# A change to a kernel

A Trainium2 kernel in Tile for eight cores. Each change is traced through the code before it is run; then its result is given, and at the end why.

## The inputs

From the reference program:

~~~python
kernel_name = 'mk_adj_resnorm_d2_adj_r2_95c6bc'
_drawn_inputs = setup_float32
def setup_float32(seed: int=0):
    np.random.seed(seed)
    _w = jnp.asarray
    def _rec_inputs():
        import jax
        import jax.numpy as jnp
        _gk = jax.random.key(0)
        x = -0.0002928 + 1 * jax.random.normal(jax.random.fold_in(_gk, 1), (2048, 512), jnp.float32)
        _a = jax.random.bernoulli(jax.random.fold_in(_gk, 2), 0.00390625, (2048, 2048))
        _a = jnp.logical_or(_a, jnp.swapaxes(_a, -1, -2))
        _a = jnp.logical_or(_a, jnp.eye(2048, dtype=bool))
        _af = _a.astype(jnp.float32)
        adj = _af
        return (x, adj)
    x, adj = _rec_inputs()
    def _L0_gnn_setup():
        import jax, jax.numpy as jnp
        import numpy as np
        N = 2048
        D_IN = 512
        H = 16
        DH = D_IN // H
        ALPHA = 0.2
        MASK_VAL = -65500.0
        key = jax.random.key(0)
        ks = jax.random.split(key, 7)
        x = jax.random.normal(ks[0], (N, D_IN), dtype=jnp.float32)
        adj = jax.random.randint(ks[1], (N, N), 0, 2).astype(jnp.float32)
        s = 1.0 / np.sqrt(D_IN)
        W_seq = jax.random.normal(ks[2], (D_IN, D_IN), dtype=jnp.float32) * s
        a1 = jax.random.normal(ks[3], (DH,), dtype=jnp.float32) / np.sqrt(DH)
        a2 = jax.random.normal(ks[4], (DH,), dtype=jnp.float32) / np.sqrt(DH)
        W_out = jax.random.normal(ks[5], (D_IN, D_IN), dtype=jnp.float32) * s
        b_out = jax.random.normal(ks[6], (D_IN,), dtype=jnp.float32) * 0.01
        return {'x': x, 'adj': adj, 'W_seq': W_seq, 'a1': a1, 'a2': a2, 'W_out': W_out, 'b_out': b_out}
    _L0_gnn_all = _L0_gnn_setup()
    _L0_gnn_in = {k: v for k, v in _L0_gnn_all.items() if k in ('W_seq', 'a1', 'a2', 'W_out', 'b_out')}
    del _L0_gnn_all
    def _L1_gnn_setup():
        import jax, jax.numpy as jnp
        import numpy as np
        N = 4096
        D = 512
        def adjacent_mat(adj):
            adj = adj + jnp.eye(adj.shape[0], dtype=adj.dtype)
            deg = jnp.sum(adj, axis=1)
            dinv = jnp.where(deg > 0, deg ** (-0.5), 0.0).astype(adj.dtype)
            return dinv[:, None] * adj * dinv[None, :]
        key = jax.random.key(0)
        k1, k2 = jax.random.split(key)
        x = jax.random.normal(k1, (N, D), dtype=jnp.float32)
        Coefficient2 = 1e-08 * jnp.ones((N, N), dtype=jnp.float32)
        A = jax.random.uniform(k2, (N, N), dtype=jnp.float32)
        return {'x': x, 'Coefficient2': Coefficient2, 'A': A}
    _L1_gnn_all = _L1_gnn_setup()
    _L1_gnn_in = {k: v for k, v in _L1_gnn_all.items() if k in ()}
    del _L1_gnn_all
    return {'x': x, 'adj': adj, 'L0_gnn_W_seq': _L0_gnn_in['W_seq'], 'L0_gnn_a1': _L0_gnn_in['a1'], 'L0_gnn_a2': _L0_gnn_in['a2'], 'L0_gnn_W_out': _L0_gnn_in['W_out'], 'L0_gnn_b_out': _L0_gnn_in['b_out']}
def setup_float32(seed=0):
    import zlib
    import numpy as np
    out = dict(_drawn_inputs(seed))
    spreads = {}
    factors = {}
    for name, (base, spread) in spreads.items():
        noise = np.random.default_rng([zlib.crc32(name.encode()), seed]).standard_normal(out[name].shape)
        drawn = base * np.exp(spread * noise) if base else spread * noise
        out[name] = jnp.asarray(drawn.astype(out[name].dtype))
    for name, factor in factors.items():
        out[name] = (out[name] * factor).astype(out[name].dtype)
    return out
def setup_inputs():
    return {k: jnp.asarray(v).astype(jnp.bfloat16) for k, v in setup_float32(0).items()}
~~~

## The kernel

This version passes the check below.

~~~python
from concourse import mybir
import concourse.bass as bass
from concourse.masks import make_identity
from concourse.replica_groups import get_cc_xor_peer_info
A = mybir.AluOpType
AF = mybir.ActivationFunctionType
BF = mybir.dt.bfloat16
F32 = mybir.dt.float32
AX = mybir.AxisListType
N, D, H, DH = 2048, 512, 16, 32
NI = 256
CLAMP = 40.0
GMAX = 2.0 ** 46
LIMIT = 40.0
VW = H * (DH + 1)
VS = VW + 2
VR = VS + 2 * H
PATTERN = ("CBAA", "CBDB")
BIG = 2.0 ** 100
HALVES = (slice(0, 256), slice(256, 512))
def input_shard_spec():
    return {"x": (("core_a", "core_b", "hbm"), None)}
def kernel(tc, ins, outs):
    nc = tc.nc
    x, adj, W, a1, a2, Wo, bo = (ins[k] for k in (
        "x", "adj", "L0_gnn_W_seq", "L0_gnn_a1", "L0_gnn_a2", "L0_gnn_W_out", "L0_gnn_b_out"))
    out = outs[0]
    with (
        tc.sbuf_pool(name="const", bufs=1) as cp,
        tc.sbuf_pool(name="big", bufs=1) as bp,
        tc.sbuf_pool(name="work", bufs=2) as wp,
        tc.sbuf_pool(name="relu", bufs=3) as rp,
        tc.sbuf_pool(name="R", bufs=6) as Rp,
        tc.sbuf_pool(name="exact", bufs=1) as xp,
        tc.psum_pool(name="pu", bufs=6) as pu,
        tc.psum_pool(name="pacc", bufs=1) as pacc,
    ):
        pm = pu
        Wt = bp.tile([128, 4, 512], BF, name="Wt")
        ab = cp.tile([128, 2, DH], BF, name="ab")
        nc.scalar.dma_start(out=ab[:, 0, :], in_=a1[:].partition_broadcast(128))
        nc.scalar.dma_start(out=ab[:, 1, :], in_=a2[:].partition_broadcast(128))
        nc.sync.dma_start(out=Wt[:], in_=W[:, :].rearrange("(t p) f -> p t f", p=128))
        xI = bp.tile([128, 2, 512], BF, name="xI")
        nc.sync.dma_start(out=xI[:], in_=x[:, :].rearrange("(t p) f -> p t f", p=128))
        pid = nc.sync.partition_id()
        arow = bp.tile([128, 2, N], BF, name="arow")
        for t in range(2):
            nc.sync.dma_start(out=arow[:, t, :], in_=adj[bass.ds(pid * NI + t * 128, 128), :])
        U16 = mybir.dt.uint16
        GT = bp.tile([128, 8, NI], BF, name="GT")
        V = bp.tile([128, 2, 8, VR], U16, name="V")
        Z = bp.tile([128, 2, 8, 512], BF, name="Z")
        Y = bp.tile([128, 2, 8, 512], BF, name="Y")
        O = [bp.tile([128, 2, 8, 256], BF, name=f"O{t}") for t in range(2)]
        ET = mybir.EngineType
        ENGS = {ET.PE, ET.DVE, ET.Activation, ET.Pool}
        with tc.collective(replica_groups=[list(range(8))], shared_outs=[GT[:], V[:], Z[:], Y[:], O[0][:], O[1][:]], sems=17) as cc:
            sm = cc.sems
            adjT = bp.tile([128, 16, NI], BF, name="adjT")
            warms = []
            SumT = bp.tile([128, 16, NI], BF, name="SumT")
            acl = bp.tile([128, 16, NI], BF, name="acl")
            def warm(n, out=None, rhs=None):
                if out is None:
                    warms.append(pm.tile([128, 512], F32, tag="m", name=f"warm{len(warms)}"))
                    out = warms[-1][:]
                if rhs is None:
                    rhs = zeros[:, 0:out.shape[1]]
                for _ in range(n):
                    nc.tensor.matmul(out, lhsT=zeros[:, 0:128], rhs=rhs, start=True, stop=True)
            def adj_block(t, tt, eng):
                pt = pm.tile([128, 8, 128], BF, tag="m", name=f"at{t}{tt}")
                for c in range(8):
                    nc.tensor.transpose(pt[:, c, :], arow[:, t, (2 * c + tt) * 128:(2 * c + tt + 1) * 128], ident[:])
                dst = adjT[:].rearrange("p (c two) i -> p two c i", two=2)[:, tt, :, t * 128:(t + 1) * 128]
                return eng(dst, pt[:])
            def sums(j4, eng):
                d = eng.tensor_tensor(out=SumT[:, 4 * j4:4 * j4 + 4, :], in0=acl[:, 4 * j4:4 * j4 + 4, :], in1=adjT[:, 4 * j4:4 * j4 + 4, :], op=A.add)
                tc.add_manual_dep(d.ins, last.ins.name, mybir.DependencyInfo(mybir.DependencyClass.Sync, mybir.DependencyReason.DATA), reason="after the attention")
            sched = tc.manual_schedule(engines=ENGS)
            sched.__enter__()
            Wa = cp.tile([128, 4, 2, 128], BF, name="Wa")
            zeros = cp.tile([128, 512], BF, name="zeros")
            nc.vector.memset(zeros[:], 0.0)
            warm(7)
            nc.vector.memset(Wa[:], 0.0)
            ident = cp.tile([128, 128], BF, name="ident")
            make_identity(nc, ident[:])
            id32 = cp.tile([128, 128], F32, name="id32")
            ones_bf = cp.tile([128, 128], BF, name="ones_bf")
            nc.vector.memset(ones_bf[:], 1.0)
            eps = cp.tile([128, 1], F32, name="eps")
            nc.vector.memset(eps[:], 1e-5)
            mhalf = cp.tile([128, 2], F32, name="mhalf")
            nc.vector.memset(mhalf[:], -0.5)
            degs = cp.tile([128, 2, 2], F32, name="degs")
            nc.vector.memset(degs[:], 1.0)
            epsd = cp.tile([128, 2], F32, name="epsd")
            Wl = cp.tile([128, 4, 2, H], BF, name="Wl")
            ohs = cp.tile([128, DH], F32, name="ohs")
            nc.vector.tensor_reduce(out=ohs[:], in_=ident[:].rearrange("p (r c) -> p c r", r=4), axis=AX.X, op=A.add)
            neg4 = cp.tile([128, 1], F32, name="neg4")
            nc.vector.tensor_scalar(out=neg4[:], in0=ohs[:, 4:5], scalar1=-1.0, scalar2=None, op0=A.mult)
            nc.vector.memset(neg4[32:64, :], 0.0)
            ohq = cp.tile([128, 4], F32, name="ohq")
            nc.vector.tensor_reduce(out=ohq[:], in_=ident[:].rearrange("p (q c) -> p q c", q=4), axis=AX.X, op=A.add)
            acol = cp.tile([128, 2], F32, name="acol")
            apr = cp.tile([128, 2, DH], F32, name="apr")
            nc.vector.tensor_tensor(out=apr[:], in0=ab[:], in1=ohs[:].unsqueeze(1).to_broadcast([128, 2, DH]), op=A.mult)
            nc.vector.tensor_reduce(out=acol[:], in_=apr[:], axis=AX.X, op=A.add)
            blk = cp.tile([128, 2, 4], BF, name="blk")
            for a in range(2):
                nc.vector.tensor_scalar(out=blk[:, a, :], in0=ohq[:], scalar1=acol[:, a:a + 1], scalar2=None, op0=A.mult)
            WT = bp.tile([128, 4, 512], BF, name="WT")
            for f in range(4):
                pt = pm.tile([128, 512], BF, tag="m", name=f"WTp{f}")
                for k in range(4):
                    nc.tensor.transpose(pt[:, k * 128:(k + 1) * 128], Wt[:, k, f * 128:(f + 1) * 128], ident[:])
                (nc.scalar.copy if f % 2 else nc.vector.tensor_copy)(WT[:, f, :], pt[:])
            xT = bp.tile([128, 4, NI], BF, name="xT")
            for kk in range(2):
                pt = pm.tile([128, 2, 256], BF, tag="m", name=f"xTp{kk}")
                for k in range(2):
                    for t in range(2):
                        nc.tensor.transpose(pt[:, k, t * 128:(t + 1) * 128], xI[:, t, (2 * kk + k) * 128:(2 * kk + k + 1) * 128], ident[:])
                (nc.scalar.copy if kk else nc.vector.tensor_copy)(xT[:, 2 * kk:2 * kk + 2, :], pt[:])
            wa = pm.tile([128, 4, 4, 2, 4], F32, tag="m", name="wa")
            for k in range(4):
                for f in range(4):
                    nc.tensor.matmul(wa[:, k, f].rearrange("p a q -> p (a q)"), lhsT=WT[:, f, k * 128:(k + 1) * 128],
                                     rhs=blk[:].rearrange("p a q -> p (a q)"), start=True, stop=True)
            Wh = Wa[:].rearrange("p k a (r c) -> p k a r c", c=32)[:, :, :, :, 0:4]
            nc.vector.tensor_copy(Wh[:, :, 1], wa[:, :, :, 1, :])
            nc.scalar.copy(Wh[:, :, 0], wa[:, :, :, 0, :])
            for a in (1, 0):
                nc.vector.tensor_tensor(out=Wl[:, :, a, :].rearrange("p k (r q) -> p k r q", q=4), in0=wa[:, :, :, a, :], in1=Wh[:, :, a], op=A.subtract)
            Vown = bp.tile([128, 2, VR], U16, name="Vown")
            nc.gpsimd.memset(Vown[:, :, VW:VS].bitcast(BF), 1.0)
            s1 = cp.tile([128, 2, H], F32, name="s1")
            s2c = cp.tile([128, 2, H], F32, name="s2c")
            Fih = cp.tile([128, 2, H], F32, name="Fih")
            GTown = bp.tile([128, NI], BF, name="GTown")
            CT = bp.tile([128, NI], BF, name="CT")
            def padded(a, dst):
                pt = pm.tile([128, NI], F32, tag="m", name=f"pad{a}")
                for k in range(4):
                    nc.tensor.matmul(pt[:], lhsT=Wa[:, k, a, :], rhs=xT[:, k, :], start=(k == 0), stop=(k == 3))
                nc.scalar.activation(dst, pt[:], AF.Exp, scale=0.8)
                nc.vector.tensor_scalar(out=dst, in0=dst, scalar1=GMAX, scalar2=1.0 / GMAX, op0=A.min, op1=A.max)
            def scores(a):
                scp = pm.tile([128, 2, H], F32, tag="m", name=f"scp{a}")
                for t in range(2):
                    o = scp[:, t, :]
                    for k in range(4):
                        lhsT = xT[:, k, t * 128:(t + 1) * 128]
                        nc.tensor.matmul(o.rearrange("p (r q) -> p r q", q=4), lhsT=lhsT,
                                         rhs=Wa[:, k, a, :].rearrange("p (r c) -> p r c", c=32)[:, :, 0:4], start=(k == 0), stop=False)
                        nc.tensor.matmul(o, lhsT=lhsT, rhs=Wl[:, k, a, :], start=False, stop=(k == 3))
                return scp
            def seq(t):
                ps = pm.tile([128, 512], F32, tag="m", name=f"seq{t}")
                for k in range(4):
                    nc.tensor.matmul(ps[:], lhsT=xT[:, k, t * 128:(t + 1) * 128], rhs=Wt[:, k, :], start=(k == 0), stop=(k == 3))
                Vh = Vown[:, t, 0:VW].bitcast(BF).rearrange("p (h d) -> p h d", h=H)
                nc.scalar.copy(Vh[:, :, DH], Fih[:, t, :])
                nc.vector.tensor_tensor(out=Vh[:, :, 0:DH], in0=ps[:].rearrange("p (h d) -> p h d", h=H),
                                        in1=Fih[:, t, :].unsqueeze(2).to_broadcast([128, H, DH]), op=A.mult)
                cc.remote_dma_broadcast_einops(V[:, t], Vown[:, t], remote_sem=sm[1 + t], repeat="R p f -> S p R f")
            off_edge = bp.tile([128, 2, 2, 4, 128], BF, name="off_edge")
            for t in range(2):
                for tt in range(2):
                    nc.gpsimd.tensor_scalar(out=off_edge[:, t, tt], in0=arow[:, t, :].rearrange("p (c two tt i) -> p c two tt i", two=2, tt=2, i=128)[:, :, 1, tt, :],
                                            scalar1=BIG, scalar2=-BIG, op0=A.mult, op1=A.add)
            padded(1, GTown[:])
            cc.remote_dma_broadcast_einops(GT[:], GTown[:], remote_sem=sm[0], repeat="R p f -> S p R f")
            s2p = scores(1)
            nc.vector.tensor_scalar(out=s2c[:], in0=s2p[:], scalar1=CLAMP, scalar2=-CLAMP, op0=A.min, op1=A.max)
            nc.scalar.activation(Fih[:], s2c[:], AF.Exp, scale=0.2)
            nc.vector.tensor_copy(Vown[:, :, VS:].bitcast(F32), s2p[:])
            padded(0, CT[:])
            s1p = scores(0)
            nc.scalar.copy(s1[:], s1p[:])
            nc.vector.tensor_reduce(out=Vown[:, :, VW + 1].bitcast(BF), in_=s1p[:], axis=AX.X, op=A.max, apply_absolute_value=True)
            seq(0)
            rhsA = bp.tile([128, 4, NI], BF, name="rhsA")
            for q in range(4):
                nc.vector.tensor_scalar(out=rhsA[:, q, :], in0=CT[:], scalar1=ohs[:, q:q + 1], scalar2=neg4[:], op0=A.mult, op1=A.add)
            adj_block(0, 0, nc.scalar.copy)
            seq(1)
            adj_block(0, 1, nc.vector.tensor_copy)
            cc.wait_inc(sm[0], 16, acquire=[GT[:]])
            for t in range(2):
                cc.wait_inc(sm[1 + t], 16, acquire=[V[:, t]])
            nc.scalar.copy(id32[:], ident[:])
            Wot = bp.tile([128, 4, 512], BF, name="Wot")
            nbz = cp.tile([128, 1], F32, name="nbz")
            brow = cp.tile([1, 512], BF, name="brow")
            x1 = bp.tile([128, 2, 512], BF, name="x1")
            zown = bp.tile([128, 2, 512], BF, name="zown")
            dz = bp.tile([128, 2, 512], F32, name="dz")
            yown = bp.tile([128, 2, 512], BF, name="yown")
            oown = [bp.tile([128, 512], BF, name=f"oown{t}") for t in range(2)]
            steps = [(t, j) for t in range(2) for j in range(16)]
            accs, Rs, rls, banks = {}, {}, {}, {}
            hns = {}
            def vh(tt, c, h):
                return V[:, tt, c, 0:VW].bitcast(BF)[:, h * 33:h * 33 + 33]
            def rank(s, rows=range(4)):
                t, j = steps[s]
                tt, c = divmod(j, 8)
                kinds = PATTERN[s % len(PATTERN)]
                if s not in banks:
                    banks[s] = [pu.tile([128, 512], F32, tag="m", name=f"u{s}_{r}") for r in range(4)]
                for r in rows:
                    nc.tensor.matmul(banks[s][r][:].rearrange("p (q i) -> p q i", q=4),
                                     lhsT=GT[32 * r:32 * r + 32, c, tt * 128:(tt + 1) * 128],
                                     rhs=rhsA[32 * r:32 * r + 32, :, t * 128:(t + 1) * 128], start=True, stop=(kinds[r] != "D"))
                for r in rows:
                    if kinds[r] == "D":
                        nc.tensor.matmul(banks[s][r][:].rearrange("p (q i) -> p q i", q=4), lhsT=off_edge[:, t, tt, c // 2, :],
                                         rhs=ident[:].unsqueeze(1).to_broadcast([128, 4, 128]), start=False, stop=True)
            def mask_of(s):
                t, j = steps[s]
                tt, c = divmod(j, 8)
                return adjT[:, 2 * c + tt, t * 128:(t + 1) * 128]
            def mask4(s, n=4):
                return mask_of(s).unsqueeze(1).to_broadcast([128, n, 128])
            def slot(s, r):
                tiles = Rs[s]
                return tiles[r][:] if r < 2 else tiles[2][:, 4 * (r - 2):4 * (r - 2) + 4, :]
            def weights(s):
                kinds = PATTERN[s % len(PATTERN)]
                Rs[s] = [Rp.tile([128, 4, 128], BF, tag="R0", name=f"R{s}_0"), Rp.tile([128, 4, 128], BF, tag="R1", name=f"R{s}_1"),
                         Rp.tile([128, 8, 128], BF, tag="R2", name=f"R{s}_2")]
                r0 = rp.tile([128, 4, 128], BF, tag="r0", name=f"rl{s}_0")
                r2 = rp.tile([128, 8, 128], BF, tag="r2", name=f"rl{s}_2")
                rls[s] = [r0[:], None, r2[:, 0:4, :], r2[:, 4:8, :], r2]
                for r in range(4):
                    uv = banks[s][r][:].rearrange("p (q i) -> p q i", q=4)
                    if kinds[r] == "B":
                        last = nc.vector.scalar_tensor_tensor(out=slot(s, r), in0=uv, scalar=1.0 if r == 1 else 0.0, in1=mask4(s), op0=A.max, op1=A.mult)
                    else:
                        nc.scalar.activation(slot(s, r) if kinds[r] == "D" else rls[s][r], uv, AF.Relu)
                        if (s, r) == (19, 0):
                            evac(0)
                        if kinds[r] == "C":
                            nc.gpsimd.tensor_tensor(out=slot(s, r), in0=rls[s][r], in1=mask4(s), op=A.mult)
                return last
            def masks(s):
                kinds = PATTERN[s % len(PATTERN)]
                if kinds[2:] == "AA":
                    return nc.vector.tensor_tensor(out=Rs[s][2][:], in0=rls[s][4][:], in1=mask4(s, 8), op=A.mult)
                for r in range(4):
                    if kinds[r] == "A":
                        nc.vector.tensor_tensor(out=slot(s, r), in0=rls[s][r], in1=mask4(s), op=A.mult)
            def two_banks(name):
                return [pacc.tile([128, 512], F32, tag=f"acc{b}", name=f"{name}_{b}") for b in range(2)]
            def new_acc(t):
                if t not in accs:
                    accs[t] = two_banks(f"acc{t}")
                return accs[t]
            def attend(s):
                t, j = steps[s]
                tt, c = divmod(j, 8)
                acc = new_acc(t)
                for k, w in ((0, 132), (1, 265)):
                    nc.tensor.matmul(acc[k][:, 0:w], lhsT=mask_of(s), rhs=V[:, tt, c, k * 264:k * 264 + w].bitcast(BF),
                                     start=(j == 0), stop=False)
                if t == 0 and 4 <= j:
                    for i in range(4 * (j - 4), 4 * (j - 4) + 4):
                        src, half = ((adjT, 1), (acl, 0), (acl, 1))[i // 16]
                        nc.tensor.matmul(acc[0][:, 264 + half:265 + half], lhsT=src[:, i % 16, half * 128:(half + 1) * 128], rhs=ones_bf[:, 0:1],
                                         start=False, stop=False)
                order = (2, 0, 1, 3) if s == 31 else (1, 2, 3, 0)
                for h in [4 * b + q for b in order for q in range(4)]:
                    k, hh = divmod(h, 8)
                    nc.tensor.matmul(acc[k][:, hh * 33:hh * 33 + 33], lhsT=slot(s, h // 4)[:, h % 4, :],
                                     rhs=vh(tt, c, h),
                                     start=False, stop=(j == 15 and h in (15, 7 if s == 31 else 3)))
            dinv = cp.tile([128, 2], F32, name="dinv")
            hdinv = cp.tile([128, 2], F32, name="hdinv")
            deg = cp.tile([128, 2], F32, name="deg")
            gpos = cp.tile([128, 2], F32, name="gpos")
            def degrees():
                nc.scalar.activation(deg[:], accs_sb[0][:, 0, 264:266], AF.Copy, bias=1.0, scale=0.5)
                nc.scalar.activation(deg[:, 0:1], accs_sb[0][:, 1, 264:265], AF.Identity, bias=deg[:, 0:1], scale=0.5)
            def degrees2():
                nc.vector.tensor_scalar(out=gpos[:], in0=deg[:], scalar1=0.0, scalar2=None, op0=A.is_gt)
                nc.vector.tensor_scalar(out=deg[:], in0=deg[:], scalar1=1e-30, scalar2=None, op0=A.max)
                nc.gpsimd.tensor_tensor(out=dinv[:], in0=deg[:], in1=mhalf[:], op=A.pow)
            def degrees3():
                nc.vector.tensor_scalar(out=degs[:, :, 0], in0=gpos[:], scalar1=-1e30, scalar2=1e30, op0=A.mult, op1=A.add)
                nc.vector.tensor_tensor(out=degs[:, :, 0], in0=degs[:, :, 0], in1=deg[:], op=A.max)
                nc.vector.tensor_scalar(out=epsd[:], in0=degs[:, :, 0], scalar1=1e-5, scalar2=None, op0=A.mult)
                nc.vector.tensor_tensor(out=dinv[:], in0=dinv[:], in1=gpos[:], op=A.mult)
                nc.vector.tensor_scalar(out=hdinv[:], in0=dinv[:], scalar1=0.5, scalar2=None, op0=A.mult)
            okc = cp.tile([1, 1], mybir.dt.int32, name="okc")
            big = cp.tile([128, 2], F32, name="big")
            ok = cp.tile([128, 2], BF, name="ok")
            okps = {}
            def guard(k):
                if k == 0:
                    nc.vector.tensor_reduce(out=big[:, 0:1], in_=V[:, :, :, VS:].bitcast(F32), axis=AX.XYZ, op=A.max, apply_absolute_value=True)
                    nc.vector.tensor_reduce(out=big[:, 1:2], in_=V[:, :, :, VW + 1].bitcast(BF), axis=AX.XY, op=A.max, apply_absolute_value=True)
                elif k == 1:
                    nc.vector.tensor_scalar(out=ok[:], in0=big[:], scalar1=LIMIT, scalar2=None, op0=A.is_le)
                elif k == 2:
                    okps[0] = ps = pm.tile([1, 1], F32, tag="m", name="okps")
                    for i in range(2):
                        nc.tensor.matmul(ps[:], lhsT=ok[:, i:i + 1], rhs=ones_bf[:, 0:1], start=(i == 0), stop=(i == 1))
                    nc.scalar.copy(okc[:], ps[:])
                else:
                    return nc.values_load(okc[0:1, 0:1], min_val=0, max_val=256)
            hids, hTs, es, pss, accs_sb, mvs, rss = {}, {}, {}, {}, {}, {}, {}
            def evac(t):
                accs_sb[t] = a_sb = wp.tile([128, 2, 266], F32, tag="accsb", name=f"accsb{t}")
                for b, n in ((0, 266), (1, 265)):
                    nc.scalar.copy(a_sb[:, b, 0:n], accs[t][b][:, 0:n])
            def exact(t):
                acc = accs[1]
                off = xp.tile([128, N], BF, name=f"off{t}", tag="off")
                nc.vector.tensor_scalar(out=off[:], in0=arow[:, t, :], scalar1=-1.0, scalar2=None, op0=A.add)
                for b in range(2):
                    z264 = zeros[:, 0:264]
                    nc.tensor.matmul(acc[b][:, 0:264], lhsT=zeros[:, 0:128], rhs=z264, start=True, stop=False)
                for h in range(H):
                    u = xp.tile([128, N], F32, name=f"xu{t}{h}", tag="xu")
                    def s2_row(q, n):
                        ps = pm.tile([128, 512], F32, tag="m", name=f"xs{t}{h}{q}{n}")
                        for k in range(4):
                            c, tt = divmod(4 * q + k, 2)
                            nc.tensor.matmul(ps[:, k * 128:(k + 1) * 128],
                                             lhsT=V[:, tt, c, VS + 2 * h:VS + 2 * h + 2].bitcast(F32).to_broadcast([128, 128]), rhs=id32[:],
                                             start=True, stop=True)
                        return ps
                    for q in range(4):
                        nc.vector.tensor_scalar(out=u[:, q * 512:(q + 1) * 512], in0=s2_row(q, 0)[:], scalar1=s1[:, t, h:h + 1], scalar2=None, op0=A.add)
                    nc.vector.scalar_tensor_tensor(out=u[:], in0=u[:], scalar=0.2, in1=u[:], op0=A.mult, op1=A.max)
                    nc.vector.scalar_tensor_tensor(out=u[:], in0=off[:], scalar=65500.0, in1=u[:], op0=A.mult, op1=A.add)
                    mx = wp.tile([128, 1], F32, tag="xm", name=f"xm{t}{h}")
                    nc.vector.tensor_reduce(out=mx[:], in_=u[:], axis=AX.X, op=A.max)
                    nc.vector.tensor_scalar(out=u[:], in0=u[:], scalar1=mx[:], scalar2=None, op0=A.subtract)
                    for q in range(4):
                        f = xp.tile([128, 512], F32, name=f"xf{t}{h}{q}", tag="xf")
                        nc.vector.tensor_scalar(out=f[:], in0=s2_row(q, 1)[:], scalar1=CLAMP, scalar2=-CLAMP, op0=A.min, op1=A.max)
                        uq = u[:, q * 512:(q + 1) * 512]
                        nc.vector.scalar_tensor_tensor(out=uq, in0=f[:], scalar=-0.2, in1=uq, op0=A.mult, op1=A.add)
                    w = [rp.tile([128, 8, 128], BF, tag="r2", name=f"xw{t}{h}{b}") for b in range(2)]
                    for b in range(2):
                        nc.scalar.activation(w[b][:].rearrange("p k i -> p (k i)"), u[:, b * 1024:(b + 1) * 1024], AF.Exp)
                    for q in range(4):
                        pt = pm.tile([128, 4, 128], BF, tag="m", name=f"xt{t}{h}{q}")
                        for k in range(4):
                            nc.tensor.transpose(pt[:, k, :], w[q // 2][:, 4 * (q % 2) + k, :], ident[:])
                        wT = rp.tile([128, 4, 128], BF, tag="r0", name=f"xwT{t}{h}{q}")
                        nc.vector.tensor_copy(wT[:], pt[:])
                        for k in range(4):
                            c, tt = divmod(4 * q + k, 2)
                            nc.tensor.matmul(acc[h // 8][:, (h % 8) * 33:(h % 8) * 33 + 33], lhsT=wT[:, k, :],
                                             rhs=vh(tt, c, h), start=False, stop=(h % 8 == 7 and q == 3 and k == 3))
            def norm(t, psum=False):
                rec = wp.tile([128, H], F32, tag="rec")
                hids[t] = hid = wp.tile([128, H, DH], BF, tag="hid", name=f"hid{t}")
                if not psum:
                    av = accs_sb[t][:, :, 0:264].rearrange("p b (h d) -> p b h d", h=8)
                    rv = rec[:].rearrange("p (b h) -> p b h", b=2)
                    nc.vector.reciprocal(rv, av[:, :, :, DH])
                    nc.vector.tensor_tensor(out=hid[:].rearrange("p (b h) d -> p b h d", b=2), in0=av[:, :, :, 0:DH], in1=rv.unsqueeze(3).to_broadcast([128, 2, 8, DH]), op=A.mult)
                    return
                for b in (0, 1):
                    av = accs[1][b][:, 0:264].rearrange("p (h d) -> p h d", h=8)
                    nc.vector.reciprocal(rec[:, 8 * b:8 * b + 8], av[:, :, DH])
                    nc.vector.tensor_tensor(out=hid[:, 8 * b:8 * b + 8, :], in0=av[:, :, 0:DH],
                                            in1=rec[:, 8 * b:8 * b + 8].unsqueeze(2).to_broadcast([128, 8, DH]), op=A.mult)
            def hidT(t):
                hTs[t] = hT = wp.tile([128, 4, 128], BF, tag="hT", name=f"hT{t}")
                hv = hids[t][:].rearrange("p h d -> p (h d)")
                for b in range(2):
                    pt = pm.tile([128, 2, 128], BF, tag="m", name=f"ht{t}{b}")
                    for d in range(2):
                        nc.tensor.transpose(pt[:, d, :], hv[:, (2 * b + d) * 128:(2 * b + d + 1) * 128], ident[:])
                    nc.scalar.copy(hT[:, 2 * b:2 * b + 2, :], pt[:])
            def wout(t, part):
                cols = slice(part * 256, part * 256 + 256)
                ps = pm.tile([128, 256], F32, tag="m", name=f"wo{t}{part}")
                nc.tensor.matmul(ps[:], lhsT=ones_bf[0:1, :], rhs=brow[:, cols], start=True, stop=False)
                for dt in range(4):
                    nc.tensor.matmul(ps[:], lhsT=hTs[t][:, dt, :], rhs=Wot[:, dt, cols], start=False, stop=(dt == 3))
                if part == 0:
                    if t not in es:
                        es[t] = wp.tile([128, 512], F32, tag="e", name=f"e{t}")
                    if t not in accs_sb:
                        accs_sb[t] = wp.tile([128, 2, 266], F32, tag="accsb", name=f"accsb{t}")
                    pss[t] = accs_sb[t][:].rearrange("p b d -> p (b d)")[:, 0:512]
                nc.scalar.activation(es[t][:, cols], ps[:], AF.Exp)
                nc.scalar.activation(pss[t][:, cols], ps[:], AF.Relu)
            def resid(t, part):
                e = es[t]
                if part == 0:
                    nc.vector.scalar_tensor_tensor(out=e[:], in0=e[:], scalar=1.0, in1=xI[:, t, :], op0=A.min, op1=A.add)
                elif part == 1:
                    nc.vector.tensor_tensor(out=e[:], in0=pss[t], in1=e[:], op=A.add)
                elif part == 2:
                    st = wp.tile([128, 6], F32, tag="st")
                    nc.vector.bn_stats(out=st[:], in_=e[:])
                    mv = mvs.setdefault(t, None) or wp.tile([128, 2], F32, tag="mv", name=f"mv{t}")
                    mvs[t] = mv
                    nc.vector.bn_aggr(out=mv[:], in_=st[:])
                else:
                    mv = mvs[t]
                    rs = rss.setdefault(t, None) or wp.tile([128, 2], F32, tag="rs2", name=f"rs2_{t}")
                    rss[t] = rs
                    if t == 1:
                        nc.scalar.activation(rs[:, 0:1], mv[:, 1:2], AF.Abs_reciprocal_sqrt, bias=epsd[:, t:t + 1], scale=degs[:, t, 0:1])
                        nc.scalar.activation(rs[:, 1:2], mv[:, 1:2], AF.Abs_reciprocal_sqrt, bias=eps[:])
                        return
                    nc.vector.scalar_tensor_tensor(out=rs[:], in0=mv[:, 1:2].to_broadcast([128, 2]), scalar=1e-5, in1=degs[:, t, :], op0=A.add, op1=A.mult)
                    nc.gpsimd.tensor_tensor(out=rs[:], in0=rs[:], in1=mhalf[:], op=A.pow)
            def make_z(t, cols=slice(0, 512)):
                e, mv, rs = es[t], mvs[t], rss[t]
                nc.vector.tensor_scalar(out=zown[:, t, cols], in0=e[:, cols], scalar1=mv[:, 0:1], scalar2=rs[:, 0:1], op0=A.subtract, op1=A.mult)
            def send_z(t, sem, cols=slice(0, 512)):
                cc.remote_dma_broadcast_einops(Z[:, t, :, cols], zown[:, t, cols], remote_sem=sem, repeat="R p f -> S p R f")
            def keep_x1(t):
                e, mv, rs = es[t], mvs[t], rss[t]
                nc.vector.tensor_scalar(out=x1[:, t, :], in0=e[:], scalar1=mv[:, 0:1], scalar2=rs[:, 1:2], op0=A.subtract, op1=A.mult)
            def keep_dz(t):
                nc.vector.tensor_scalar(out=dz[:, t, :], in0=zown[:, t, :], scalar1=dinv[:, t:t + 1], scalar2=None, op0=A.mult)
            def hidT_half(t, b):
                if t not in hTs:
                    hTs[t] = wp.tile([128, 4, 128], BF, tag="hT", name=f"hT{t}")
                hv = hids[t][:].rearrange("p h d -> p (h d)")
                pt = pm.tile([128, 2, 128], BF, tag="m", name=f"htl{t}{b}")
                for d in range(2):
                    nc.tensor.transpose(pt[:, d, :], hv[:, (2 * b + d) * 128:(2 * b + d + 1) * 128], ident[:])
                nc.scalar.copy(hTs[t][:, 2 * b:2 * b + 2, :], pt[:])
            def lag(s):
                return 5 if s < 8 else 4 if s < 14 or 19 <= s < 26 else 3
            done = 0
            for s in range(32):
                if s == 31:
                    rank(s, (0, 1))
                    attend(done)
                    done += 1
                    rank(s, (2, 3))
                else:
                    rank(s)
                if s == 21:
                    hidT(0)
                if s in (23, 24):
                    wout(0, s - 23)
                while done <= s - lag(s):
                    attend(done)
                    done += 1
                if s >= 30:
                    masks(2 * s - 32)
                last = weights(s)
                if 2 <= s < 30:
                    masks(s - 2)
                if s == 2:
                    late = adj_block(1, 0, nc.vector.tensor_copy)
                    for d in (nc.sync.dma_start(out=acl[:], in_=adj[:, bass.ds(pid * NI, NI)].rearrange("(t p) f -> p t f", p=128)),
                              nc.sync.dma_start(out=Wot[:], in_=Wo[:, :].rearrange("(t p) f -> p t f", p=128)),
                              nc.sync.dma_start(out=brow[:], in_=bo[:].unsqueeze(0))):
                        tc.add_manual_dep(d.ins, late.ins.name, mybir.DependencyInfo(mybir.DependencyClass.Sync, mybir.DependencyReason.DATA), reason="late load")
                if s == 3:
                    adj_block(1, 1, nc.vector.tensor_copy)
                if s < 5:
                    warm(4, new_acc(0)[0][:, 264:512])
                if s in (8, 9, 10):
                    guard(s - 8)
                if s == 19:
                    norm(0)
                if s == 20:
                    degrees()
                if s == 20:
                    degrees2()
                if s == 22:
                    degrees3()
                if 25 <= s < 29:
                    resid(0, s - 25)
                if s == 30:
                    nc.vector.scalar_tensor_tensor(out=nbz[:], in0=mvs[0][:, 0:1], scalar=-1.0, in1=rss[0][:, 0:1], op0=A.mult, op1=A.mult)
            nc.scalar.activation(zown[:, 0, :], es[0][:], AF.Identity, bias=nbz[:], scale=rss[0][:, 0:1])
            send_z(0, sm[3])
            for s in range(done, 32):
                attend(s)
            po = [pm.tile([128, 256], F32, tag="m", name=f"wo1{k}") for k in range(2)]
            for k, cols in enumerate(HALVES):
                nc.tensor.matmul(po[k][:], lhsT=ones_bf[0:1, :], rhs=brow[:, cols], start=True, stop=False)
            norm(1, True)
            for b in (0, 1):
                warm(1)
                hidT_half(1, b)
            warm(1)
            for j4, eng in ((0, nc.vector), (1, nc.vector), (2, nc.gpsimd), (3, nc.gpsimd)):
                sums(j4, eng)
            ex = wp.tile([128, 2, 266], F32, tag="accsb", name="accsb1")
            accs_sb[1] = ex
            ex = ex[:].rearrange("p b d -> p (b d)")[:, 0:512]
            es[1] = e = wp.tile([128, 512], F32, tag="e", name="e1")
            st1 = wp.tile([128, 2, 6], F32, tag="st1")
            mvs[1] = wp.tile([128, 2], F32, tag="mv", name="mv1")
            for k, dt in ((0, 0), (0, 1), (1, 0), (1, 1), (0, 2), (0, 3), (1, 2), (1, 3)):
                nc.tensor.matmul(po[k][:], lhsT=hTs[1][:, dt, :], rhs=Wot[:, dt, HALVES[k]], start=False, stop=(dt == 3))
            for k, cols in enumerate(HALVES):
                nc.vector.scalar_tensor_tensor(out=e[:, cols], in0=po[k][:], scalar=0.0, in1=xI[:, 1, cols], op0=A.max, op1=A.add)
                nc.scalar.activation(ex[:, cols], po[k][:], AF.Exp)
            for k, cols in enumerate(HALVES):
                nc.vector.scalar_tensor_tensor(out=e[:, cols], in0=ex[:, cols], scalar=1.0, in1=e[:, cols], op0=A.min, op1=A.add)
            for k, cols in enumerate(HALVES):
                nc.vector.bn_stats(out=st1[:, k, :], in_=e[:, cols])
            nc.vector.bn_aggr(out=mvs[1][:], in_=st1[:])
            resid(1, 3)
            keep_x1(0)
            for i, cols in enumerate(HALVES):
                make_z(1, cols)
                send_z(1, sm[4 + i], cols)
            keep_dz(0)
            keep_dz(1)
            keep_x1(1)
            def propagate(ps, lhs, src, tt, t, cols):
                for r in range(8):
                    nc.tensor.matmul(ps, lhsT=lhs[:, 2 * r + tt, t * 128:(t + 1) * 128], rhs=src[:, tt, r, cols],
                                     start=False, stop=(tt == 1 and r == 7))
            def second_layer(again, send):
                def bank(i, t, k):
                    return pm.tile([128, 256], F32, tag="m", name=f"y{i}_{int(again)}{t}{k}")
                def open_y2(t):
                    y2[t, 0], y2[t, 1] = bank(2, t, 0)[:], ya[t][:, 0:256]
                    for k in range(2):
                        nc.tensor.matmul(y2[t, k], lhsT=ident[:], rhs=x1[:, t, HALVES[k]], start=True, stop=False)
                y1, y2 = {}, {}
                ya = two_banks(f"y2a{int(again)}")
                cc.wait_inc(sm[14] if again else sm[3], 32 if again else 16, acquire=[Z[:, 0:2]] if again else [Z[:, 0]])
                for k, cols in enumerate(HALVES):
                    for t in range(2):
                        y1[t, k] = bank(1, t, k)
                        for r in range(8):
                            nc.tensor.matmul(y1[t, k][:], lhsT=SumT[:, 2 * r, t * 128:(t + 1) * 128], rhs=Z[:, 0, r, cols], start=(r == 0), stop=False)
                for t in range(2):
                    open_y2(t)
                for k, cols in enumerate(HALVES):
                    if not again:
                        cc.wait_inc(sm[4 + k], 16, acquire=[Z[:, 1, :, cols]])
                    for t in range(2):
                        propagate(y1[t, k][:], SumT, Z, 1, t, cols)
                        nc.vector.scalar_tensor_tensor(out=yown[:, t, cols], in0=y1[t, k][:], scalar=hdinv[:, t:t + 1], in1=dz[:, t, cols], op0=A.mult, op1=A.add)
                        cc.remote_dma_broadcast_einops(Y[:, t, :, cols], yown[:, t, cols], remote_sem=sm[15] if again else sm[6 + 2 * k + t], repeat="R p f -> S p R f")
                if again:
                    cc.wait_inc(sm[15], 64, acquire=[Y[:]])
                st = wp.tile([128, 2, 2, 6], F32, tag="st2")
                mv = wp.tile([128, 2, 2], F32, tag="mv2")
                rs = wp.tile([128, 2], F32, tag="rs2f")
                nb = wp.tile([128, 2], F32, tag="nb2")
                def y2_part(t, k, tt):
                    if not again and t == 0:
                        cc.wait_inc(sm[6 + 2 * k + tt], 16, acquire=[Y[:, tt, :, HALVES[k]]])
                    propagate(y2[t, k], adjT, Y, tt, t, HALVES[k])
                y2_part(0, 0, 0)
                y2_part(0, 0, 1)
                y2_part(1, 0, 0)
                for t in range(2):
                    if t == 0:
                        nc.vector.bn_stats(out=st[:, 0, 0, :], in_=y2[0, 0])
                    else:
                        y2_part(1, 0, 1)
                        nc.vector.bn_stats(out=st[:, 1, 0, :], in_=y2[1, 0])
                    for tt in range(2):
                        y2_part(t, 1, tt)
                    nc.vector.bn_stats(out=st[:, t, 1, :], in_=y2[t, 1])
                    nc.vector.bn_aggr(out=mv[:, t, :], in_=st[:, t])
                    nc.scalar.activation(rs[:, t:t + 1], mv[:, t, 1:2], AF.Abs_reciprocal_sqrt, bias=eps[:])
                    nc.vector.scalar_tensor_tensor(out=nb[:, t:t + 1], in0=mv[:, t, 0:1], scalar=-1.0, in1=rs[:, t:t + 1], op0=A.mult, op1=A.mult)
                    nc.vector.tensor_scalar(out=oown[t][:, HALVES[0]], in0=y2[t, 0], scalar1=mv[:, t, 0:1], scalar2=rs[:, t:t + 1], op0=A.subtract, op1=A.mult)
                    nc.scalar.activation(oown[t][:, HALVES[1]], y2[t, 1], AF.Identity, bias=nb[:, t:t + 1], scale=rs[:, t:t + 1])
                    send(t)
            def send_rank0(t):
                for arm in tc.SwitchCoreId([ET.Pool], n=128):
                    r = arm.logical % 8
                    for k, cols in enumerate(HALVES):
                        if r == 0:
                            n = sum(get_cc_xor_peer_info(arm.logical + q, q).peer_dma_mask.bit_count() for q in range(1, 8))
                            cc.wait_inc(sm[10 + 2 * t + k], n, acquire=[O[t][:, k]])
                        else:
                            peer = get_cc_xor_peer_info(arm.logical, r)
                            cc.remote_dma(O[t][:, k, r, :], oown[t][:, cols], remote_sem=sm[10 + 2 * t + k], pid=peer.peer_pid, routing_id=peer.peer_routing_id,
                                          dma_engine_mask=peer.peer_dma_mask)
            def store(t):
                ov = out[:, :].rearrange("(r t p) (k f) -> t k p r f", t=2, p=128, k=2)
                for arm in tc.SwitchCoreId([ET.SP], n=128):
                    if arm.logical % 8 == 0:
                        nc.sync.dma_start(out=out[t * 128:(t + 1) * 128, :], in_=oown[t][:])
                        for k in range(2):
                            nc.sync.dma_start(out=ov[t, k, :, 1:8], in_=O[t][:, k, 1:8])
            second_layer(False, send_rank0)
            okv = guard(3)
            sched.__exit__(None, None, None)
            for t in range(2):
                store(t)
            with tc.If(okv < 256, preferred_fallthrough_block=False):
                accs[1] = two_banks("accx")
                for t in range(2):
                    exact(t)
                    norm(t, True)
                    hidT(t)
                    for part in range(2):
                        wout(t, part)
                    for part in range(4):
                        resid(t, part)
                    make_z(t)
                    send_z(t, sm[14])
                    keep_x1(t)
                    keep_dz(t)
                second_layer(True, lambda t: cc.remote_dma_broadcast_einops(Z[:, t], oown[t][:], remote_sem=sm[16], repeat="R p f -> S p R f"))
                cc.wait_inc(sm[16], 32, acquire=[Z[:]])
                for t in range(2):
                    nc.vector.tensor_copy(O[t][:], Z[:, t].rearrange("p r (k f) -> p k r f", k=2))
                for t in range(2):
                    store(t)
~~~

## The check

Each version is built for the chip and then run in the instruction-level simulator with its race detector on. The run must end, and the outputs must be finite and agree with the reference within bounds. A version can fail by a data race, a semaphore race, a deadlock, NaN or inf, wrong values, a read of memory that it has not written, or a refusal by the build. The simulator fills memory that was never written with NaN and refuses most reads of bytes that still belong to an earlier tile. Tile gives a tile its slot at its first write; tiles of one tag take their slots in the order in which the code first writes them, while other ready work may be reordered; a deadlock over slots is found when the kernel is built. The race detector takes semaphore waits and drains, with what follows from them, as order. Queue order serves between TensorE's matmuls and transposes, except in the row-tile case below; on another engine it does not order a compute instruction's write after an earlier compute instruction's read, whatever the distance. It also counts as data races, when nothing orders them, two engines on one PSUM bank and 32-partition quadrant, reads included; two matmuls from different row tiles of one tiling mode into one bank and quadrant; and two Pool instructions in which different Q7 cores both read or both write the same 16 partitions, the cores being counted from each operand's start partition. A wait on an engine's compute instruction covers its earlier compute instructions. Most reads of SBUF or PSUM bytes last written under another tensor's name are refused, padding included.

## Change 1, to the kernel above

~~~diff
--- before.py
+++ after.py
@@ -286,15 +286,15 @@
                 nc.scalar.activation(deg[:], accs_sb[0][:, 0, 264:266], AF.Copy, bias=1.0, scale=0.5)
                 nc.scalar.activation(deg[:, 0:1], accs_sb[0][:, 1, 264:265], AF.Identity, bias=deg[:, 0:1], scale=0.5)
             def degrees2():
-                nc.vector.tensor_scalar(out=gpos[:], in0=deg[:], scalar1=0.0, scalar2=None, op0=A.is_gt)
-                nc.vector.tensor_scalar(out=deg[:], in0=deg[:], scalar1=1e-30, scalar2=None, op0=A.max)
+                nc.gpsimd.tensor_scalar(out=gpos[:], in0=deg[:], scalar1=0.0, scalar2=None, op0=A.is_gt)
+                nc.gpsimd.tensor_scalar(out=deg[:], in0=deg[:], scalar1=1e-30, scalar2=None, op0=A.max)
                 nc.gpsimd.tensor_tensor(out=dinv[:], in0=deg[:], in1=mhalf[:], op=A.pow)
             def degrees3():
-                nc.vector.tensor_scalar(out=degs[:, :, 0], in0=gpos[:], scalar1=-1e30, scalar2=1e30, op0=A.mult, op1=A.add)
-                nc.vector.tensor_tensor(out=degs[:, :, 0], in0=degs[:, :, 0], in1=deg[:], op=A.max)
-                nc.vector.tensor_scalar(out=epsd[:], in0=degs[:, :, 0], scalar1=1e-5, scalar2=None, op0=A.mult)
-                nc.vector.tensor_tensor(out=dinv[:], in0=dinv[:], in1=gpos[:], op=A.mult)
-                nc.vector.tensor_scalar(out=hdinv[:], in0=dinv[:], scalar1=0.5, scalar2=None, op0=A.mult)
+                nc.gpsimd.tensor_scalar(out=degs[:, :, 0], in0=gpos[:], scalar1=-1e30, scalar2=1e30, op0=A.mult, op1=A.add)
+                nc.gpsimd.tensor_tensor(out=degs[:, :, 0], in0=degs[:, :, 0], in1=deg[:], op=A.max)
+                nc.gpsimd.tensor_scalar(out=epsd[:], in0=degs[:, :, 0], scalar1=1e-5, scalar2=None, op0=A.mult)
+                nc.gpsimd.tensor_tensor(out=dinv[:], in0=dinv[:], in1=gpos[:], op=A.mult)
+                nc.gpsimd.tensor_scalar(out=hdinv[:], in0=dinv[:], scalar1=0.5, scalar2=None, op0=A.mult)
             okc = cp.tile([1, 1], mybir.dt.int32, name="okc")
             big = cp.tile([128, 2], F32, name="big")
             ok = cp.tile([128, 2], BF, name="ok")
@@ -312,7 +312,7 @@
                     nc.scalar.copy(okc[:], ps[:])
                 else:
                     return nc.values_load(okc[0:1, 0:1], min_val=0, max_val=256)
-            hids, hTs, es, pss, accs_sb, mvs, rss = {}, {}, {}, {}, {}, {}, {}
+            hids, hTs, es, pss, accs_sb, mvs, rss, wops = {}, {}, {}, {}, {}, {}, {}, {}
             def evac(t):
                 accs_sb[t] = a_sb = wp.tile([128, 2, 266], F32, tag="accsb", name=f"accsb{t}")
                 for b, n in ((0, 266), (1, 265)):
@@ -383,10 +383,12 @@
                     nc.scalar.copy(hT[:, 2 * b:2 * b + 2, :], pt[:])
             def wout(t, part):
                 cols = slice(part * 256, part * 256 + 256)
-                ps = pm.tile([128, 256], F32, tag="m", name=f"wo{t}{part}")
+                wops[t, part] = ps = pm.tile([128, 256], F32, tag="m", name=f"wo{t}{part}")
                 nc.tensor.matmul(ps[:], lhsT=ones_bf[0:1, :], rhs=brow[:, cols], start=True, stop=False)
                 for dt in range(4):
                     nc.tensor.matmul(ps[:], lhsT=hTs[t][:, dt, :], rhs=Wot[:, dt, cols], start=False, stop=(dt == 3))
+            def wout_act(t, part):
+                cols, ps = slice(part * 256, part * 256 + 256), wops[t, part]
                 if part == 0:
                     if t not in es:
                         es[t] = wp.tile([128, 512], F32, tag="e", name=f"e{t}")
@@ -400,7 +402,7 @@
                 if part == 0:
                     nc.vector.scalar_tensor_tensor(out=e[:], in0=e[:], scalar=1.0, in1=xI[:, t, :], op0=A.min, op1=A.add)
                 elif part == 1:
-                    nc.vector.tensor_tensor(out=e[:], in0=pss[t], in1=e[:], op=A.add)
+                    (nc.gpsimd if t == 0 else nc.vector).tensor_tensor(out=e[:], in0=pss[t], in1=e[:], op=A.add)
                 elif part == 2:
                     st = wp.tile([128, 6], F32, tag="st")
                     nc.vector.bn_stats(out=st[:], in_=e[:])
@@ -456,6 +458,8 @@
                 if s >= 30:
                     masks(2 * s - 32)
                 last = weights(s)
+                if s in (23, 24):
+                    wout_act(0, s - 23)
                 if 2 <= s < 30:
                     masks(s - 2)
                 if s == 2:
@@ -607,6 +611,7 @@
                     hidT(t)
                     for part in range(2):
                         wout(t, part)
+                        wout_act(t, part)
                     for part in range(4):
                         resid(t, part)
                     make_z(t)
~~~

### Trace

1. The diff by hunk.
- `degrees2`: `gpos` and `deg` ops move from `nc.vector` to `nc.gpsimd`; SBUF [128,2] F32 const tiles.
- `degrees3`: five ops on `degs`, `epsd`, `dinv`, `hdinv` move to `nc.gpsimd`; same SBUF tiles.
- A dict `wops` is added.
- `wout` is split: the matmuls stay in `wout`, the two activations move to `wout_act`; PSUM tag "m" (6 bufs), SBUF tags "e", "accsb".
- `resid` part 1: for t == 0 the add of `pss` and `e` goes to gpsimd, [128,512] F32, in both the main pass and the fallback.
- Main loop: `wout_act(0, s - 23)` is called after `weights(s)` at s = 23, 24.
- Fallback: `wout_act(t, part)` follows `wout(t, part)`.

2. Operand legality in `degrees2`/`degrees3`. `deg` is `cp.tile([128, 2], F32)`, as are `gpos`, `dinv`, `hdinv`, `epsd`; `degs` is [128,2,2] F32 in cp. All are SBUF, so the rule of the Trainium skill's PSUM page that GpSimd cannot touch PSUM is kept. `tensor_scalar` on gpsimd with mult/add already stands in `off_edge`. The ops `is_gt`, `max`, `mult`, `add` are ordinary ALU ops; `pow` already runs there. Scalars are immediates. Does Pool refuse `is_gt` or a `max`? The Trainium skill does not list an ALU op limit for Pool; the passing kernel has no Pool `is_gt`. Elementwise max is named in its engine selection table as slow on GPSIMD, so it exists there. `is_gt` remains an open but small risk.

3. Pool to Pool order. `gpos` is written by Pool and read by Pool in `degrees3`; `deg` max is in place, then `pow` reads it. Each operand starts at partition 0 and spans 128, so core k writes and reads the same 16 partitions. The GPSIMD page warns only for a reader of partitions that a different core wrote. The detector's case also requires different cores on the same partitions, and the starts are all 0. Moreover Tile tracks RAW/WAR/WAW through the tile access history and emits waits. Is a Pool write after an earlier Pool read ordered? `gpos` reads `deg`, then `deg` is rewritten by `max`: a same-engine WAR, which Tile tracks as a dependency and for which it generates the semaphores. The same form stood on the vector engine, where queue order also does not order a write after a read. On Pool, the passing code has in-place `nc.gpsimd.tensor_tensor(out=rs[:], in0=rs[:], ...)`. In `degrees3`, `dinv` is in place after `pow` wrote it. Closed by Tile's dependency tracking.

4. Cross-engine readers of these. `degs` was initialised by `nc.vector.memset(degs[:], 1.0)`, rewritten by Pool in column 0; read by vector at `resid(0, 3)` (s = 28) and scalar for t = 1. `epsd` is read by scalar at `resid(1, 3)`. `hdinv`, `dinv` are read by vector. Tile adds the waits. `degs[:, :, 0]` has stride 2 elements, 8 bytes, legal.

5. Could the manual schedule deadlock? `manual_schedule(engines=ENGS)` keeps code order for PE, DVE, Activation, Pool. Pool's order at s = 20: `weights(20)` puts C for r = 0 on Pool (s = 20 even: "CBAA"), then `degrees2` on Pool waiting on scalar `degrees()`, which follows `weights(20)` on ScalarE. `degrees` reads `accs_sb[0]`, written by `evac(0)` at (19, 0). `evac(0)` waits for the end of attend for step 15.

6. Is attend(15) issued on PE before s = 19's ScalarE work needs it? lag(18) = 3, so at s = 18 `done <= 15` issues attend(15); before that at s = 14..18 lag is 3. attend(15) needs R of step 15. So evac can run at s = 19. The Pool chain then depends on nothing later. `degrees3` at s = 22 is after `weights(22)`'s Pool multiply. No backward edge.

7. `wout` split at s = 23. Order in the trip: `rank(23)` allocates four "m" banks; `wout(0,0)` allocates a fifth, writes by PE; then attend; then `weights(23)` reads the four rank banks; then `wout_act` reads the `wo00` bank. Six slots are shared by tag "m". Next at s = 24: `rank(24)` needs four banks. First-write order: u23_0..3, wo00, u24_0..3, wo01, u25_0..3. Slot cycle: u24_0 takes the one remaining or freed; all freed by ScalarE/DVE instructions coming earlier in code than anything dependent on u24. Is `wo00` freed by ScalarE at the end of weights(23), before weights(24) on ScalarE? Yes: its two activations come in code right after weights(23).

8. The potential cycle: does weights(23) on ScalarE or DVE wait for a PE instruction queued behind a PE instruction waiting on wo00's release? weights(23) reads u23, written earlier in PE order. It writes `Rs[23]` slots (6 bufs), needing release of R of step 17: attend(17) reads them. lag(23) = 4: attend(19) is issued in s = 23, so attend(17) was issued earlier, at s = 21. PE at s = 23: rank(23), wout(0,0), attend(19). wout(0,0) needs slot: prior m tiles u22_0..3 and the two `ht` tiles at s = 21; these are freed by weights(22) and the hidT copy, earlier on Act and DVE. Then PE rank(24) waits for weights(23) and, at most, wout_act(0,0): both depend on PE work before rank(24). No cycle. R1 of step 23 is written by DVE, same conclusion.

9. Slot r0/r2 pools: `rp` bufs=3, rl23 needs rl20 release: the C multiply on Pool of s = 20, and masks(20) on DVE at s = 22. DVE masks(20) was in code before. Pool C at s = 20 precedes degrees2. For rl23_0 on r = 0 (s odd: "CBDB"): C on Pool. Fine.

10. SBUF tags in `wout_act`: `es[0]` tag "e" first written at wout_act(0,0); `accs_sb[0]` exists from `evac(0)`, so `pss[0]` is its first 512 columns flat. Writing `pss` overwrites accsb0 columns; readers `norm(0)` (s = 19) and `degrees` (s = 20) precede in code. degrees reads [:,0,264:266] and [:,1,264], flat 264, 265 and 530. Those are read at s = 20, before s = 23. `pss[0][:, 0:256]` and 256:512 are both written before part 1. Same as before the change.

11. Does `resid(0, 0)` at s = 25 precede anything? `e` is complete after wout_act(0,1) at s = 24. Yes. In part 0 DVE writes e; in part 1 (s = 26) Pool reads `pss[0]`, reads/writes e: SBUF, F32, starts at partition 0. `pss` was written by ScalarE and is SBUF (wp). Part 2 (s = 27) DVE bn_stats waits on Pool. Pool order at s = 26: after C multiply of weights(26). Would bn_stats on DVE waiting for Pool block a cycle? Pool's add waits on DVE part 0 of s = 25 only; Pool's earlier C work waits on Act relus and R0 slots; R0 of s = 26 needs attend(20), issued at s = 24. s = 27's DVE wait cannot feed those. Closed.

12. Closing dict use: `wops[t, part]` in the fallback is written by `wout(t, part)` before `wout_act(t, part)`, and keys overwrite for t = 0. In the fallback `wout` is called after `hidT(t)`; `es[0]` and `accs_sb[0]` exist from the main pass, `accs_sb[1]` too, `es[1]` too. Are those tiles still live? wp tags with bufs=2: "accsb" has accsb0, accsb1 only; "e" has e0, e1. No later allocation, as before.

13. Values: the Pool arithmetic is fp32 on the ordinary path, and `-1e30*gpos+1e30` is exactly 0 when gpos = 1. `pow` sees the clamped deg. The results match within bounds. Part 1 adds are fp32.

14. Pool against the collective: `send_z`, remote DMAs and `SwitchCoreId([ET.Pool])` come after the loop; the sends issued by the collective keep the code order. Sums on Pool are after the loop.

15. Weighing. The riskiest new access is Pool's `e`/`pss` add at s = 26, closed by `pss[t] = accs_sb[t]...` being SBUF and by Tile's waits between DVE, Pool and DVE. The split of `wout` holds one bank slightly longer, closed by the release preceding weights(24) in ScalarE order. The remaining doubt is Pool `is_gt` with the build. A pass is forecast.

Verdict before the run: it passes the check (chance of passing: 86 in 100).

### Result

The version was refused by the build.

~~~text
AssertionError: tensor_tensor on nc.gpsimd: max with in0 dt.float32, in1 dt.float32 and out dt.float32 has no Pool-engine datapath: with a floating-point out the Pool engine runs only pow, or add, subtract and mult on floating-point inputs (neuron-cc: NCC_IBIR766 "the Pool engine only supports pow/add/subtract/mult for float TensorTensor", or NCC_IXCG966 / NCC_IXCG083 when in0 is a 32- or 64-bit integer); use nc.vector.tensor_tensor
~~~

## Trying a fix

The message refuses a `tensor_tensor` on `nc.gpsimd` with op max and dt.float32 for in0, in1 and out: with a floating-point output Pool runs only pow, add, subtract and mult. The only such line is the second of `degrees3`, on `degs[:, :, 0]` and `deg`, which the change moved from `nc.vector`. `degrees2`, traced at s = 20, was accepted before `degrees3` at s = 22, so its `tensor_scalar` forms with is_gt and max are not what is refused. A repair needs the same values from an allowed op. Here `degs[:, :, 0]` is 0 where `gpos` is 1 and 1e30 where it is 0, and `deg` is at least 1e-30. The sum is then `deg` or, after fp32 rounding, 1e30: exactly the maximum. Add keeps the whole chain on Pool; a return to `nc.vector` would undo the line's move.

~~~diff
--- before.py
+++ after.py
@@ -292,5 +292,5 @@
             def degrees3():
                 nc.gpsimd.tensor_scalar(out=degs[:, :, 0], in0=gpos[:], scalar1=-1e30, scalar2=1e30, op0=A.mult, op1=A.add)
-                nc.gpsimd.tensor_tensor(out=degs[:, :, 0], in0=degs[:, :, 0], in1=deg[:], op=A.max)
+                nc.gpsimd.tensor_tensor(out=degs[:, :, 0], in0=degs[:, :, 0], in1=deg[:], op=A.add)
                 nc.gpsimd.tensor_scalar(out=epsd[:], in0=degs[:, :, 0], scalar1=1e-5, scalar2=None, op0=A.mult)
                 nc.gpsimd.tensor_tensor(out=dinv[:], in0=dinv[:], in1=gpos[:], op=A.mult)
~~~

Add on float32 operands is among the ops that the message allows, and both branches give the maximum exactly. The other moved `tensor_tensor` ops are mult and add. The build stopped at s = 22, so it had not yet reached the last three ops of `degrees3`, the split `wout`, or the Pool add at s = 26. Their slots and order close by count: four rank banks and one output bank fit six slots. A pass is likely, with some risk from that unbuilt remainder. Chance of passing: 88 in 100.

The patched version passed the check.

The run confirms the add on Pool and, as one build with it, the parts of the change that the first build had not reached; none of them was tested alone. The patch cures the fault, keeps every moved op on Pool, adds no order and gives up nothing of the change. No other printed Pool `tensor_tensor` needs the same mending. The patched version was not run on a chip.

## Why change 1 failed

The rule comes from the message: on Pool, a `tensor_tensor` is judged by its op together with its dtypes, and a floating-point output leaves only a short list of ops. The refused form says nothing against a `tensor_scalar` with the same op: the patched version keeps both `is_gt` and a scalar max on Pool. Before the change the line was legal because it ran on `nc.vector`.

On a chip. The build refuses this version, so no program exists and nothing reaches a chip.

The trace in hindsight. Step 2 went wrong. It said that `is_gt`, `max`, `mult` and `add` "are ordinary ALU ops", and of elementwise max that "it exists there", because the engine selection table names it as slow on GPSIMD. That row speaks of elementwise work in general and gives no dtype, so it does not show a float `tensor_tensor` max to be legal. The doubt was then placed on `is_gt`, a `tensor_scalar` op that the patched version keeps on Pool.

The step also checked the ops as a group and did not separate `tensor_tensor` from `tensor_scalar`. The printed kernel gave a hint: its Pool `tensor_tensor` calls use only mult, pow and, through `sums`, add. Max as a `tensor_tensor` on Pool was new in the change. That is no rule, but it marked the call as one to question.

Step 15 repeats the misplaced doubt. Three slips had no effect on the result. Step 11 says that Pool's add waits on DVE part 0 "only", but the add also reads `pss[0]` and so needs ScalarE's Relu writes of s = 23 and 24; those stand earlier in the code and close no cycle. Step 9 counts `masks(20)` among the releases that step 23 needs, but with "CBDB" `rl23_2` is never written and takes no slot. Step 14 puts the remote DMAs after the loop, but the `GT` and `V` broadcasts stand before it.

To carry over. When an elementwise `tensor_tensor` moves from `nc.vector` to `nc.gpsimd`, check its op against its dtypes call by call: by the message, a floating-point output allows only pow, or add, subtract and mult on floating-point inputs there.
